# A change to a kernel

A Trainium2 kernel in raw Bass. Each change is traced through the code before it is run; then its result is given, and at the end why.

## The inputs

From the reference program:

~~~python
kernel_name = 'mk_prb_d1_jaxref_r4_e2324d'
_drawn_inputs = setup_inputs
def setup_inputs(seed: int=0):
    np.random.seed(seed)
    _w = jnp.asarray
    def _L0_attn_setup():
        import jax, jax.numpy as jnp
        import numpy as np
        import math
        N_HEADS = 16
        DIM = 256
        B, S = (2, 512)
        def _split_heads(x, n_heads):
            b, s, d = x.shape
            dh = d // n_heads
            return x.reshape(b, s, n_heads, dh).transpose(0, 2, 1, 3)
        key = jax.random.key(seed)
        ks = jax.random.split(key, 9)
        std = 0.02
        inp = {'query': jax.random.normal(ks[0], (B, S, DIM), dtype=jnp.float32), 'mask': jnp.ones((B, S), dtype=jnp.int64), 'q_w': jax.random.normal(ks[1], (DIM, DIM), dtype=jnp.float32) * std, 'q_b': jnp.zeros((DIM,), dtype=jnp.float32), 'k_w': jax.random.normal(ks[2], (DIM, DIM), dtype=jnp.float32) * std, 'k_b': jnp.zeros((DIM,), dtype=jnp.float32), 'v_w': jax.random.normal(ks[3], (DIM, DIM), dtype=jnp.float32) * std, 'v_b': jnp.zeros((DIM,), dtype=jnp.float32), 'out_w': jax.random.normal(ks[4], (DIM, DIM), dtype=jnp.float32) * std, 'out_b': jnp.zeros((DIM,), dtype=jnp.float32)}
        return inp
    _L0_attn_in = _L0_attn_setup()
    def _L0_ffn_setup():
        import jax, jax.numpy as jnp
        import numpy as np
        FP8_MAX = 448.0
        def quant_fp8(x):
            amax = jnp.max(jnp.abs(x)).astype(jnp.float32)
            scale = jnp.minimum(FP8_MAX / jnp.maximum(amax, 1e-12), FP8_MAX)
            x_fp8 = jnp.clip(x * scale, -FP8_MAX, FP8_MAX).astype(jnp.float8_e4m3fn)
            return (x_fp8, 1.0 / scale)
        key = jax.random.key(seed)
        k1, k2, k3 = jax.random.split(key, 3)
        B, S, IN, OUT = (4, 2048, 256, 256)
        input = jax.random.normal(k1, (B, S, IN), dtype=jnp.float32)
        bound = 1.0 / np.sqrt(IN)
        weight = jax.random.uniform(k2, (OUT, IN), dtype=jnp.float32, minval=-bound, maxval=bound)
        bias = jax.random.uniform(k3, (OUT,), dtype=jnp.float32, minval=-bound, maxval=bound)
        return {'input': input, 'weight': weight, 'bias': bias}
    _L0_ffn_in = _L0_ffn_setup()
    _d = {'L0_attn_query': _L0_attn_in['query'], 'L0_attn_mask': _L0_attn_in['mask'], 'L0_attn_q_w': _L0_attn_in['q_w'], 'L0_attn_q_b': _L0_attn_in['q_b'], 'L0_attn_k_w': _L0_attn_in['k_w'], 'L0_attn_k_b': _L0_attn_in['k_b'], 'L0_attn_v_w': _L0_attn_in['v_w'], 'L0_attn_v_b': _L0_attn_in['v_b'], 'L0_attn_out_w': _L0_attn_in['out_w'], 'L0_attn_out_b': _L0_attn_in['out_b'], 'L0_ffn_weight': _L0_ffn_in['weight'], 'L0_ffn_bias': _L0_ffn_in['bias']}
    _x0 = _d['L0_attn_query']
    _d['L0_attn_query'] = jax.random.normal(jax.random.fold_in(jax.random.key(seed), 1), (1, 4096, 256), dtype=_x0.dtype)
    del _x0
    return _d
def setup_inputs(seed=0):
    import zlib
    import numpy as np
    out = dict(_drawn_inputs(seed))
    spreads = {'L0_attn_q_b': (0.0, 0.8),
     'L0_attn_k_b': (0.0, 0.8),
     'L0_attn_v_b': (0.0, 0.316),
     'L0_attn_out_b': (0.0, 0.1)}
    factors = {'L0_attn_q_w': 8.0, 'L0_attn_k_w': 8.0, 'L0_attn_v_w': 8.0}
    for name, (base, spread) in spreads.items():
        noise = np.random.default_rng([zlib.crc32(name.encode()), seed]).standard_normal(out[name].shape)
        drawn = base * np.exp(spread * noise) if base else spread * noise
        out[name] = jnp.asarray(drawn.astype(out[name].dtype))
    for name, factor in factors.items():
        out[name] = (out[name] * factor).astype(out[name].dtype)
    return out
~~~

## The kernel

This version passes the check below. Parts that the changes do not touch are left out, as marked.

~~~python
from contextlib import ExitStack
import concourse.bass as bass
from concourse import mybir
ALU = mybir.AluOpType
ACT = mybir.ActivationFunctionType
AX = mybir.AxisListType
F32 = mybir.dt.float32
BF16 = mybir.dt.bfloat16
F16 = mybir.dt.float16
I32 = mybir.dt.int32
P = 128
HEADS = 16
# ... lines 13 to 19 left out
PARTS = 2
Q_TERMS = (0, 0, 1)
K_TERMS = (0, 1, 0)
TERMS = len(Q_TERMS)
GROUPS = 2
GROUP = 64
# ... lines 26 to 43 left out
WIDE = 2
BUFS = 3
RING = 16
VCOLS = 32
def program(nc, x, wq, bq, wk, bk, wv, bv, wo, bo, wf, bf, out):
    _, S, D = x.shape
    DH = D // HEADS
    KD = D // P
    NT = S // P
    CHUNK = 512
    CT = CHUNK // P
    NCH = S // CHUNK
    QB = 4
    UQ = QB * CHUNK
    UNITS = S // UQ
    KT = S // P
    STEPS = UNITS * KT
    UT = UQ // P
    KROWS = TERMS * DH
    STACK = KROWS + PARTS
    UG = UQ // GROUPS
    GT = UG // P
    LOADS = 16 * GROUPS * TERMS
    BLOCKS = P // (PARTS * UT)
    ROW_LOADS = 16 * PARTS * QB
    ALL_ROW_LOADS = 16 * GROUPS * PARTS * BLOCKS
# ... lines 70 to 73 left out
    D_AT = (8, 17, 29, 37, 46, 55)
    MAX_AT = 25
    LATE_D_AT = ((4, 13, 25, 37, 45, 55), (4, 13, 25, 36, 45, 54))
    LATE_MAX_AT = 21
    LATE_AT = (33, 63)
# ... lines 79 to 84 stand in the diff
    HE, HD = UNITS * AE, UNITS * D_BLOCKS
    SLOTS = RING // WIDE
    SAMPLED = VCOLS
    KEY_TILES = P // VCOLS
    SCALE = float(DH) ** -0.5
# ... lines 90 to 100 stand in the diff
    with ExitStack() as ctx:
        def sb(name, shape, dt=F32):
            return ctx.enter_context(nc.sbuf_tensor(name, shape, dt))
        def sem(name):
            return ctx.enter_context(nc.semaphore(name))
        x_all = sb("x_all", [P, NT, D])
        xn_all = sb("xn_all", [P, NT, D])
        ctxT = xn_all.rearrange("p t d -> p (t d)").rearrange("p (k u t x) -> p k u t x", k=KD, u=UNITS, t=UT)
        ctx_out = [sb(f"ctx_out{i}", [P, CHUNK]) for i in range(UNITS)]
        v_all = sb("v_all", [P, NT, D])
# ... lines 111 to 131 left out
        v_st = sb("v_st", [P, KT, VCOLS])
        probs = sb("probs", [P, RING * CHUNK])
        xnT_words = KD * CHUNK
        xnT = [probs[:, n * xnT_words:(n + 1) * xnT_words].rearrange("p (k c) -> p k c", k=KD) for n in range(NCH)]
# ... lines 136 to 153 left out
        o_junk = sb("o_junk", [P, CHUNK])
# ... lines 155 to 164 left out
        parts = [part_words[:, i * PARTS * CHUNK:(i + 1) * PARTS * CHUNK].rearrange("p (a c) -> p a c", a=PARTS)
                 for i in range(4)]
# ... lines 167 to 177 left out
        banks = ctx.enter_context(nc.psum_tensor("banks", [P, 8, CHUNK], F32))
        misc = banks[:, 7, :]
        x_in = [sem(f"x_in{i}") for i in range(5)]
        q_scaled = sem("q_scaled")
        w_in = {n: sem(f"w_in_{n}") for n in "qkvof"}
# ... lines 183 to 185 left out
        fills = sem("fills")
# ... lines 187 to 201 left out
        xT_ready = sem("xT_ready")
        xT_saved = sem("xT_saved")
# ... lines 204 to 216 left out
        lo_done = sem("lo_done")
        parts_saved = [sem(f"parts_saved{i}") for i in range(4)]
        v_mm = sem("v_mm")
        v_done = sem("v_done")
# ... lines 221 to 277 left out
        class Pass:
            def __init__(self, tag, full):
# ... lines 280 to 289 left out
                self.misc_full = sem(f"{tag}_misc_full")
                self.misc_free = sem(f"{tag}_misc_free")
                self.row_ready = sem(f"{tag}_row_ready")
                self.max_half = sem(f"{tag}_max_half")
                self.chain = sem(f"{tag}_chain")
# ... lines 295 to 301 left out
                self.links_0 = 0 if full else self.max_links
                self.max_jobs = UT * (S // CHUNK) if full else 1
# ... lines 304 to 310 stand in the diff
                    self.places_before.append(self.places_before[-1] + lay.places)
                    self.takes_before.append(self.takes_before[-1] + len(lay.takes))
# ... lines 313 to 324 stand in the diff
                return self.places_before[h * UNITS + u]
            def take_0(self, h, u):
                if self.full:
                    return h * self.head_takes + (u * len(self.layouts[0].takes) + D_0)
                return D_0 + self.takes_before[h * UNITS + u]
        SAVES, CTX_0, D_0 = 16 * QB, 1, 1
        first = Pass("a", False)
        second = Pass("b", True)
        LO_0, SAVED_0, V_0 = 4, 16, 4
        CONSTS, FILLS = 4, 4
# ... lines 335 to 338 left out
        def bank_of(o, par):
# ... lines 340 to 345 stand in the diff
            else:
                o, par, i = 1 - (i - LATE // 2) // (LATE // 4), 1, i % (LATE // 4)
            return o, 2 * (i // 2) + par, i % 2
# ... lines 349 to 369 left out
        def span(start, count):
            return slice(start, start + count) if isinstance(start, int) else bass.ds(start, count)
# ... lines 372 to 375 left out
        def load_q(eng, c, head, u):
            rows = bass.ds(head * DH, DH)
            for i_term, i in enumerate(Q_TERMS):
                src = q_dram[i, rows, u * UQ:(u + 1) * UQ].rearrange("r (c g x) -> g r c x", g=GROUPS,
                                                                     x=UG // CT)
                for g in range(GROUPS):
                    at = g * GROUP + i_term * DH
                    eng.dma_start(q_st[at:at + DH, u * UG:(u + 1) * UG].rearrange("r (c x) -> r c x", x=UG // CT),
                                 src[g]).then_inc(c.q_in[u], 16)
# ... lines 385 to 416 left out
        def _(sp):
            wn = {"q": wq, "k": wk, "v": wv, "o": wo, "f": wf}
            def load_w(n):
                sp.dma_start(w_sb[n][:, :, :], wn[n].rearrange("(k p) n -> p k n", p=P)).then_inc(w_in[n], 16)
            def load_x(t0, t1, s):
                sp.dma_start(x_all[:, t0:t1, :], x_v[:, t0:t1, :]).then_inc(s, 16)
            for t in range(0, CT, 2):
                load_x(t, t + 2, x_in[0])
            load_w("q")
            load_w("k")
# ... lines 427 to 434 stand in the diff
                sp.sem_inc(s, n)
            for i in range(4):
                sp.sem_inc(parts_saved[i], SAVED_0)
            for c in (first, second):
# ... lines 439 to 442 left out
                sp.sem_inc(c.ctx_ready, CTX_0)
# ... lines 444 to 467 stand in the diff
                for i_term, i in enumerate(K_TERMS):
                    for g in range(GROUPS):
                        at = g * GROUP + i_term * DH
                        sp.dma_start(k_st[at:at + DH, cols], k_dram[i, rows, cols]
                                     ).then_inc((*c.k_in, c.k_first)[piece], 16)
            def load_rows(c, u, count):
                sp.wait_ge(c.row_ready, count)
                for i in range(PARTS):
                    for g in range(GROUPS):
                        at = g * GROUP + KROWS + i
                        for j in range(QB // GROUPS):
                            r0 = (QB // GROUPS * g + j) * PARTS * UT + i * UT
                            to = q_st[at:at + 1, u * UG + j * CHUNK:u * UG + (j + 1) * CHUNK]
                            sp.dma_start(to.rearrange("o (t x) -> o t x", x=PARTS * UT), neg_row[r0:r0 + UT, :]
                                         ).then_inc(c.row_in[u], 16)
            def load_all_rows(c, u, count):
                sp.wait_ge(c.row_ready, count)
                for i in range(PARTS):
                    for g in range(GROUPS):
                        at, r0 = g * GROUP + KROWS + i, i * UT + g * GT
                        to = q_st[at:at + 1, u * UG:(u + 1) * UG].rearrange("o (t b x) -> o b t x", t=GT, x=PARTS * UT)
                        for b in range(BLOCKS):
                            first_row = b * PARTS * UT + r0
                            sp.dma_start(to[:, b], neg_row[first_row:first_row + GT, :]).then_inc(c.row_in[u], 16)
            def save_context(c, h, u):
# ... lines 493 to 495 left out
                for qb in range(QB):
                    cols = slice(qb * VCOLS, (qb + 1) * VCOLS)
# ... lines 498 to 502 left out
            def load_first_head(c):
                load_k(c, 0, 2)
                for u in range(2):
                    load_k(c, 0, u)
# ... lines 507 to 524 stand in the diff
            def load_late(n):
                for slot in range(len(LATE_AT)):
                    o, chunk, part = late_item(n * len(LATE_AT) + slot)
                    at = chunk * CHUNK + part * LATE_COLS
                    sp.dma_start(late_x[:, slot], xnT_dram[:, :, at:at + LATE_COLS]).then_inc(late_x_in[slot], 16)
            def save_late(n):
                for slot in range(len(LATE_AT)):
                    i = n * len(LATE_AT) + slot
                    o, chunk, part = late_item(i)
                    buf, saved = late_parts[i % LATE_BUFS], late_saved[i % LATE_BUFS]
                    sp.wait_ge(late_ready, i + 1)
                    at = chunk // 2 * CHUNK + chunk % 2 * UQ
                    for a in range(PARTS):
                        rows = (q_dram, k_dram)[o][a, P:2 * P, at:at + CHUNK]
                        if o:
                            sp.dma_start(rows[:, part * LATE_COLS:(part + 1) * LATE_COLS], buf[:, a, :]).then_inc(saved, 16)
# ... lines 541 to 553 left out
            def attend(c):
# ... lines 555 to 558 left out
                for h in range(HEADS):
# ... lines 560 to 573 left out
                        for i in scales_loaded(h, 0):
                            share_reciprocals(sp, i)
# ... lines 576 to 613 stand in the diff
                    n = again * GROUPS_OUT + i
                    if not again and i == FLAG_AT + 1:
# ... lines 616 to 635 left out
        def _(pool):
# ... lines 637 to 641 left out
            constant(pool.memset(ident[:, :], 0.0))
            constant(pool.affine_select(out=ident[:, :], in_=ident[:, :], compare_op=ALU.not_equal, fill=1.0, base=0,
# ... lines 644 to 662 stand in the diff
                    for b in range(2):
                        t0 = g * CT + 2 * b
# ... lines 665 to 677 left out
        def _(act):
# ... lines 679 to 682 left out
            def copy_turned(n):
                for k in range(KD):
                    act.wait_ge(turned, n * 2 + (k + 1))
# ... lines 686 to 692 stand in the diff
            root(0)
            copy_turned(0)
            act.wait_ge(scale_ready, 2)
            root(1)
            for n in range(NCH):
                if n % 2 == 0 and 0 < n < NCH - 2:
                    root(n // 2 + 2)
                if n == NCH - 2:
# ... lines 701 to 709 stand in the diff
                    copy_turned(n + 1)
# ... lines 711 to 714 left out
            act.wait_ge(xT_saved, 16 * NCH)
            def attend(c):
                def exps(h, a):
                    u = a // AE
                    lay = c.layout(h, u)
# ... lines 720 to 750 left out
        def _(dve):
# ... lines 752 to 770 left out
            LN_LINKS, LN_GROUPS = 8, NT // 8 + 1
            ln_links = [0]
            def ln_step(ins):
                ln_links[0] += 1
# ... lines 775 to 783 stand in the diff
            scale_links = [0]
# ... lines 785 to 788 left out
            def largest_weights():
                dve.wait_ge(qk_bias_in, 16 * 2)
                dve.tensor_reduce(w_max[:, 2:4], qk_bias[:, :, :], AX.X, ALU.max, apply_absolute_value=True)
                for i, n in enumerate("qk"):
                    dve.wait_ge(w_in[n], 16)
                    last = dve.tensor_reduce(w_max[:, i:i + 1], w_sb[n][:, :, :], AX.XY, ALU.max,
                                             apply_absolute_value=True)
                last.then_inc(w_max_ready, 1)
# ... lines 797 to 830 left out
            def normalise_rows(g):
                w = len(tiles_of(g))
                rows = [ln[:, i, 0:w] for i in range(6)]
                even, odd = stats[:, 0:w, 0:3], stats[:, 0:w, 3:6]
                dve.tensor_tensor(rows[1], even[:, :, 1], odd[:, :, 1], ALU.add)
                dve.tensor_tensor(rows[2], even[:, :, 1], odd[:, :, 1], ALU.subtract)
                ln_step(dve.tensor_tensor(rows[3], even[:, :, 2], odd[:, :, 2], ALU.add))
                dve.tensor_scalar(rows[5], rows[1], 0.5, None, ALU.mult)
                dve.tensor_tensor(rows[4], rows[2], rows[2], ALU.mult)
                ln_step(dve.tensor_scalar(rows[3], rows[3], 1.0 / D, EPS, ALU.mult, ALU.add))
                dve.scalar_tensor_tensor(out=rows[0], in0=rows[4], scalar=0.25, in1=rows[3],
                                         op0=ALU.mult, op1=ALU.add).then_inc(var_ready, 1)
                if g == 0:
                    largest_weights()
                dve.wait_ge(root_ready, g + 1)
                ln_step(dve.reciprocal(rows[2], rows[1]))
                ln_step(dve.tensor_tensor(rows[3], rows[2], rows[2], ALU.mult))
                ln_step(dve.tensor_tensor(rows[3], rows[3], rows[0], ALU.mult))
                ln_step(dve.tensor_scalar(rows[3], rows[3], -0.5, 1.5, ALU.mult, ALU.add))
                ln_step(dve.tensor_tensor(rows[4], rows[2], rows[3], ALU.mult))
                for i, t in enumerate(tiles_of(g)):
                    last = dve.tensor_scalar(xn_all[:, t, :], x_all[:, t, :], ln[:, 5, i:i + 1],
                                             ln[:, 4, i:i + 1], ALU.subtract, ALU.mult)
                last.then_inc(xn_first if g == 0 else xn_ready, 1)
                if g == 0:
                    share_largest()
                    part_scales()
                    scale_weights()
                assert ln_links[0] == (g + 1) * LN_LINKS
            def remainders(n):
                for o in range(2):
                    buf = parts[buffer_of(o, n % 2)]
                    dve.wait_ge(hi_done, n * 2 + (o + 1))
                    dve.scalar_tensor_tensor(out=buf[:, 1, :], in0=bank_of(o, n % 2), scalar=qk_bias[:, o, 0:1],
                                             in1=buf[:, 0, :], op0=ALU.add, op1=ALU.subtract).then_inc(lo_done, 1)
# ... lines 866 to 872 stand in the diff
            dve.wait_ge(fills, 1)
            dve.memset(v_st[:, :, DH:DH + 1], 1.0).then_inc(fills, 1)
            dve.memset(k_st[:, :].bitcast(F32), TWO_ROW_WEIGHTS).then_inc(fills, 1)
            dve.memset(q_st[:, :].bitcast(F32), TWO_HEADROOMS).then_inc(fills, 1)
# ... lines 877 to 882 left out
            def largest_of_x(g):
                link(dve.tensor_reduce(amax[:, 0, g:g + 1], xn_all[:, g * 8:(g + 1) * 8, :], AX.XY, ALU.max,
                                       apply_absolute_value=True))
            def largest():
                dve.wait_ge(w_in["f"], 16)
# ... lines 888 to 904 stand in the diff
                make_scale(1)
# ... lines 906 to 923 left out
            def attend(c):
                MAX_LINKS, SUM_LINKS, HEAD_LINKS = c.max_links, c.sum_links, c.head_links
# ... lines 926 to 941 left out
                def turned_maxima(ins, taken, count, link0):
                    ins.then_inc(taken, 1)
                    dve.wait_ge(taken, count)
                    chain(dve.tensor_reduce(mcol[:, :], o_junk.rearrange("p (t k) -> p t k", t=UT), AX.X, ALU.max),
                          link0 + 1)
                    minus_maxima(link0 + 1)
# ... lines 948 to 978 left out
                def take_sums(h, u, link0):
                    dve.wait_ge(c.pv_done, h * STEPS + (PV_0 + (u + 1) * KT))
                    if c.full:
                        dve.wait_ge(c.ctx_ready, h * UNITS + (u + CTX_0))
                        dve.transpose(o_sb[:, :], banks[:, 6, :]).then_inc(c.acc_free, 1)
                        dve.wait_ge(c.acc_free, h * 2 + (u + 1 + ACC_0))
                        return
                    if h:
                        dve.wait_ge(ctx_saved[u], h * 2 * SAVES)
                    chain(dve.tensor_copy(o_sb[:, :], banks[:, 6, :]), link0 + 1)
                    dve.scalar_tensor_tensor(out=ctx_out[u][:, :], in0=banks[:, 7, :], scalar=1.0, in1=o_sb[:, :],
                                             op0=ALU.mult, op1=ALU.add, accum_out=o_inf[:, span(h * 2 + u, 1)]
                                             ).then_inc(c.ctx_ready, 1)
                    dve.wait_ge(c.ctx_ready, h * UNITS + (u + 1 + CTX_0))
                    dve.sem_inc(c.acc_free, 1)
                def block_at(h, u, n):
                    return h * (UNITS * D_BLOCKS) + (u * D_BLOCKS + n)
                def d_block(h, u, n):
# ... lines 997 to 1022 left out
                    if n >= 2:
                        dve.wait_ge(c.pv_done, h * STEPS + (PV_0 + u * KT + lay.sum_at[D_PAIRS[n - 2][0]] + 1))
                    dve.scalar_tensor_tensor(out=d_probs.bitcast(I32)[:, to], in0=horner[:, :], scalar=CURVE_SCALE,
                                             in1=words[:, :], op0=ALU.mult, op1=ALU.add).then_inc(c.d_ready, 1)
                def normalise(h, u, link0):
                    sums = o_sb[:, :].rearrange("p (t v) -> p t v", v=VCOLS)
                    chain(dve.reciprocal(rden[:, :], sums[:, :, DH]), link0 + 1)
                    chain(dve.tensor_tensor(sums[:, :, 0:DH], sums[:, :, 0:DH],
                                            rden[:, :].unsqueeze(2).to_broadcast([P, UT, DH]), ALU.mult), link0 + 2)
# ... lines 1032 to 1045 stand in the diff
                    dve.wait_ge(xq_in, h * 16 + 16)
                    dve.wait_ge(c.d_ready, block_at(h + 1, 0, 0))
# ... lines 1048 to 1056 left out
                def unit_sampled(h, u, lk):
# ... lines 1058 to 1074 left out
                    if n == 0:
                        weight_scales()
# ... lines 1077 to 1083 stand in the diff
                        unit_sampled(h, u, lk)
                        lk = lk + (MAX_LINKS + SUM_LINKS)
                def sums(h, u, link0):
                    take_sums(h, u, link0)
                    normalise(h, u, link0)
                def head_full(h):
                    lk = h * HEAD_LINKS
# ... lines 1091 to 1098 left out
                    sums(h, 1, lk + (2 * MAX_LINKS + SUM_LINKS))
                if c.full:
                    with dve.Fori(0, HEADS) as h:
                        head_full(h)
# ... lines 1103 to 1109 stand in the diff
                for i, g in enumerate(OUT_ORDER):
# ... lines 1111 to 1149 left out
        def _(pe):
# ... lines 1151 to 1157 left out
            def turn(n):
                pe.wait_ge(xn_ready, n // 2 + 1)
                turn_tiles(n)
# ... lines 1161 to 1167 stand in the diff
                return xT.rearrange("f (i j p) -> f j i p", i=CT, j=QB) if o == 0 else xT
            def project(n):
                for o in range(2):
                    pe.wait_ge(lo_done, n * 2 + (LO_0 - 4 + o + 1))
                    for k in range(KD):
                        last = pe.matmul(bank_of(o, n % 2), w_sb["qk"[o]][:, k, 0:P],
                                         chunk_columns(xnT[n][:, k, :], o), start=(k == 0), stop=(k == KD - 1))
                    last.then_inc(qk_done, 1)
            def project_v(n):
                for b in range(2):
                    pe.wait_ge(v_done, n * 2 + (V_0 - 2 + b + 1))
                    for j in range(2):
                        for k in range(KD):
                            t = 2 * b + j
                            last = pe.matmul(banks[:, 6 + b, j * D:(j + 1) * D],
                                             xnT[n][:, k, t * P:(t + 1) * P], w_sb["v"][:, k, :],
                                             start=(k == 0), stop=(k == KD - 1))
                    last.then_inc(v_mm, 1)
            pe.wait_ge(xn_first, 1)
# ... lines 1187 to 1198 stand in the diff
                        pe.wait_ge(c.max_half, halves)
                    rows = slice(g * GROUP, g * GROUP + KROWS)
                    for j in range(QB // GROUPS):
                        at, to = v * UG + j * CHUNK, VCOLS * (QB // GROUPS * g + j)
                        last = pe.matmul(banks[to:to + SAMPLED, bank, :], k_st[rows, 0:SAMPLED], q_st[rows, at:at + CHUNK],
                                         start=True, stop=True, tile_position=(g * GROUP, to))
                    last.then_inc(done if g else c.max_half, 1)
                def all_max_jobs(h, v):
                    for s in (c.q_in[v], c.k_first, *c.k_in):
                        pe.wait_ge(s, h * LOADS + LOADS)
# ... lines 1209 to 1274 left out
                def late_projection(h, u, p, slot):
# ... lines 1276 to 1280 left out
                    for k in range(KD):
                        x_cols = late_x[:, slot, k, :]
                        last = pe.matmul(banks[:, bank_at(h, u, p), 0:LATE_COLS], late_w[:, o, k, :],
                                         x_cols if o else x_cols.rearrange("f (i j p) -> f j i p", i=CT // 2, j=QB),
                                         start=(k == 0), stop=(k == KD - 1))
                    last.then_inc(c.st_done, 1)
                def weighted_sum(h, u, at):
                    lay = c.layout(h, u)
# ... lines 1289 to 1294 stand in the diff
                    for j in range(QB // WIDE):
                        if (kt, j) in D_PAIRS:
                            n = D_PAIRS.index((kt, j))
                            pe.wait_ge(c.d_ready, h * HD + (u * D_BLOCKS + n + 1))
                            src = d_probs[:, n % 2 * HALF:(n % 2 + 1) * HALF]
                        else:
# ... lines 1301 to 1303 left out
                            src = probs[:, slot:slot + WIDE * CHUNK]
# ... lines 1305 to 1328 left out
                def last_sums(h):
                    lay = c.layout(h, UNITS - 1)
# ... lines 1331 to 1333 left out
                def sampled_heads():
                    for h in range(HEADS):
# ... lines 1336 to 1341 stand in the diff
                                    maximum_scores(h, u, p)
# ... lines 1343 to 1356 left out
                if c.full:
# ... lines 1358 to 1369 stand in the diff
            def outputs(c, again):
                for i, g in enumerate(OUT_ORDER):
# ... lines 1372 to 1376 left out
                    for b in range(2):
# ... lines 1378 to 1383 left out
                        last.then_inc(ffn_done, 1)
# ... lines 1385 to 1388 left out
                    for b in range(2):
                        pe.wait_ge(out_ready, n * 2 + (b + 1))
                        for j in range(2):
                            for k in range(KD):
                                t = g // UNITS * CT + 2 * b + j
                                last = pe.matmul(banks[:, 2 + b, j * D:(j + 1) * D],
# ... lines 1395 to 1401 stand in the diff
            pe.wait_ge(flag_ready, 1)
            ok = pe.value_load(flag[0:1, 0:1], min_val=0, max_val=P)
            with pe.If(ok < P):
# ... lines 1405 to 1407 left out
                pe.wait_ge(second.misc_free, second.all_jobs)
# ... lines 1409 to 1432 left out
~~~

## The check

Each version is built for the chip and then run in the instruction-level simulator with its race detector on. The run must end, and the outputs must be finite and agree with the reference within bounds. A version can fail by a data race, a semaphore race, a deadlock, NaN or inf, wrong values, a read of memory that it has not written, or a refusal by the build. The simulator fills memory that was never written with NaN and refuses most reads of bytes that still belong to an earlier tile.

## Change 1, to the kernel above

~~~diff
--- before.py
+++ after.py
@@ -79,6 +79,8 @@
     LATE_UNITS = 16
     LATE = LATE_UNITS * len(LATE_AT)
     LATE_COLS = CHUNK // 2
+    LAST_D_AT = (8, 17, 28, 36, 45, 54)
+    CHUNK_AT = (*range(0, NCH, 2), *range(1, NCH, 2))
     LATE_BUFS = 4
     HALF = 2 * CHUNK
     AE = PAIRS - D_BLOCKS
@@ -90,11 +92,10 @@
     UNIT = LOG2E * FRACTION
     NORM = float(D) ** 0.5
     TO_EXP = SCALE / QK_SCALE
-    NH1 = HEADS + 1
     assert HEADROOM / TO_EXP / ROW_WEIGHT == HEADROOM_ROW
     assert (KD, UNITS, DH, KROWS, RING % WIDE, GROUPS, WIDE) == (2, 2, 16, 48, 0, 2, 2)
-    q_dram = nc.dram_tensor("q_parts", [PARTS, NH1 * DH, S], F16, kind="Internal").ap()
-    k_dram = nc.dram_tensor("k_parts", [PARTS, NH1 * DH, S], F16, kind="Internal").ap()
+    q_dram = nc.dram_tensor("q_parts", [PARTS, HEADS * DH, S], F16, kind="Internal").ap()
+    k_dram = nc.dram_tensor("k_parts", [PARTS, HEADS * DH, S], F16, kind="Internal").ap()
     den_dram = nc.dram_tensor("denominators", [KD, UNITS, HEADS // KD, UQ], F32, kind="Internal").ap()
     rden_dram = nc.dram_tensor("reciprocals", [KD, UNITS, HEADS // KD, UQ], F32, kind="Internal").ap()
     xnT_dram = nc.dram_tensor("xnT_copy", [P, KD, S], F32, kind="Internal").ap()
@@ -304,7 +305,7 @@
                 self.all_jobs = HEADS * UNITS * self.max_jobs if full else 1
                 self.layouts = [Layout(D_AT)] if full else [
                     [Layout(LATE_D_AT[u], LATE_MAX_AT, LATE_AT) for u in range(UNITS)],
-                    [Layout(D_AT, MAX_AT) for u in range(UNITS)]]
+                    [Layout(D_AT, MAX_AT) for u in range(UNITS)], [None, Layout(LAST_D_AT)]]
                 self.places_before, self.takes_before = [0], [0]
                 for n in range(0 if full else HEADS * UNITS):
                     lay = self.layout(n // UNITS, n % UNITS)
@@ -313,12 +314,13 @@
                 self.head_places = UNITS * self.layouts[0].places if full else None
                 self.head_takes = UNITS * len(self.layouts[0].takes) if full else None
                 self.all_takes = HEADS * self.head_takes if full else self.takes_before[-1]
-                lays = self.layouts if full else self.layouts[0] + self.layouts[1]
+                lays = self.layouts if full else self.layouts[0] + self.layouts[1] + self.layouts[2][1:]
                 self.summed = [max(lay.summed[half] for lay in lays) for half in range(2)]
             def layout(self, h, u):
                 if self.full:
                     return self.layouts[0]
-                return self.layouts[0 if h * UNITS + u < LATE_UNITS else 1][u]
+                n = h * UNITS + u
+                return self.layouts[0 if n < LATE_UNITS else 2 if n == HEADS * UNITS - 1 else 1][u]
             def place_0(self, h, u):
                 if self.full:
                     return h * self.head_places + u * self.layouts[0].places
@@ -340,6 +342,7 @@
             return banks[:, 2 + 2 * par + o, :]
         def buffer_of(o, par):
             return 2 * par + o
+        FIRST_Q, FIRST_MAX = 5, 6
         def late_item(i):
             if i < LATE // 2:
                 o, par, i = i % 2, 0, i // 2
@@ -427,8 +430,11 @@
             for i, b in enumerate((bq, bk)):
                 sp.dma_start(qk_bias[:, i, :], b.rearrange("(k p) -> p k", p=P),
                              allow_slow_non_contiguous=True).then_inc(qk_bias_in, 16)
-            load_x(CT, 8, x_in[1])
-            load_x(8, 16, x_in[2])
+            def load_chunks(positions, s):
+                for m in positions:
+                    load_x(CHUNK_AT[m] * CT, (CHUNK_AT[m] + 1) * CT, s)
+            load_chunks((1,), x_in[1])
+            load_chunks((2, 3), x_in[2])
             for s, n in ((lo_done, LO_0), (v_done, V_0),
                          (y_done, 2), (res_done, 2), (out_ready, 2),
                          (out_saved[0], OUT_0), (out_saved[1], OUT_0)):
@@ -444,24 +450,24 @@
             load_w("v")
             for i in range(2):
                 sp.dma_start(bv_sb[:, i, :], bv.partition_broadcast(P)).then_inc(v_bias_in, 16)
-            load_x(16, 24, x_in[3])
-            load_x(24, 32, x_in[4])
+            load_chunks((4, 5), x_in[3])
+            load_chunks((6, 7), x_in[4])
             load_w("f")
             load_w("o")
             for t, b in ((bo_sb, bo), (bf_sb, bf)):
                 for i in range(2):
                     sp.dma_start(t[:, i, :], b.partition_broadcast(P)).then_inc(of_bias_in, 16)
-            def save_parts(n, outputs):
+            def save_parts(m):
+                n = CHUNK_AT[m]
                 cols = span(n // 2 * CHUNK + n % 2 * UQ, CHUNK)
-                for o in outputs:
-                    sp.wait_ge(lo_done, n * 2 + (LO_0 + o + 1))
-                    buf, saved = parts[buffer_of(o, n % 2)], parts_saved[buffer_of(o, n % 2)]
-                    dram = (q_dram, k_dram)[o][:, :, cols].rearrange("a r c -> r a c")
-                    sp.dma_start(dram[0:P], buf[:, :, :]).then_inc(saved, 16)
-                    sp.dma_start(dram[HEADS * DH:NH1 * DH], buf[0:DH, :, :]).then_inc(saved, 16)
-            def save_turned(n):
-                sp.wait_ge(xT_ready, n * 2 + 2)
-                sp.dma_start(xnT_dram[:, :, span(n * CHUNK, CHUNK)], xnT[n]).then_inc(xT_saved, 16)
+                for o in range(2):
+                    sp.wait_ge(lo_done, m * 2 + (LO_0 + o + 1))
+                    i = buffer_of(o, m % 2)
+                    sp.dma_start((q_dram, k_dram)[o][:, 0:P, cols].rearrange("a r c -> r a c"), parts[i][:, :, :]
+                                 ).then_inc(parts_saved[i], 16)
+            def save_turned(m):
+                sp.wait_ge(xT_ready, m * 2 + 2)
+                sp.dma_start(xnT_dram[:, :, span(CHUNK_AT[m] * CHUNK, CHUNK)], xnT[m]).then_inc(xT_saved, 16)
             def load_k(c, head, piece):
                 rows = bass.ds(head * DH, DH)
                 cols = (slice(P, S // 2), slice(S // 2, S), slice(0, P))[piece]
@@ -507,18 +513,20 @@
                     load_q(sp, c, 0, u)
             def save_second(n):
                 save_parts(n, n // 2, n % 2, 1)
-            for n in range(NCH - 1):
-                save_turned(n)
-                save_parts(n, (0, 1))
-            sp.wait_ge(fills, FILLS)
-            sp.wait_ge(parts_saved[buffer_of(1, 0)], SAVED_0 + 32 * (NCH // 2))
-            load_k(first, 0, 2)
-            load_k(first, 0, 0)
-            save_turned(NCH - 1)
-            save_parts(NCH - 1, (0, 1))
-            load_rows(first, 0, 1)
+            for m in range(NCH):
+                save_turned(m)
+                save_parts(m)
+                if m == FIRST_Q - 1:
+                    sp.wait_ge(fills, FILLS)
+                    for par in range(2):
+                        sp.wait_ge(parts_saved[buffer_of(1, par)], SAVED_0 + 16 * (NCH // 4))
+                    load_k(first, 0, 2)
+                    load_k(first, 0, 0)
+                if m == FIRST_MAX - 1:
+                    load_rows(first, 0, 1)
             for o in range(2):
-                sp.wait_ge(parts_saved[buffer_of(o, 1)], SAVED_0 + 32 * (NCH // 2))
+                for par in range(2):
+                    sp.wait_ge(parts_saved[buffer_of(o, par)], SAVED_0 + 16 * (NCH // 2))
             load_k(first, 0, 1)
             load_q(sp, first, 0, 1)
             sp.wait_ge(xT_saved, 16 * NCH)
@@ -576,38 +584,43 @@
                     sp.wait_ge(c.st_done, end_0)
                     if not c.full:
                         unit_end(h, 0)
-                    load_q(sp, c, nxt, 0)
+                    if nxt < HEADS:
+                        load_q(sp, c, nxt, 0)
                     if not c.full:
                         sp.wait_ge(xq_used, h + 1)
                         half_cols = xnT_dram.rearrange("p k s -> p (k s)")
                         sp.dma_start(xq, half_cols[:, bass.ds(h * CHUNK, CHUNK)]).then_inc(xq_in, 16)
                     sp.wait_ge(c.st_done, end_0 + (last.first_read + 1))
-                    load_k(c, nxt, 2)
+                    if nxt < HEADS:
+                        load_k(c, nxt, 2)
                     save_context(c, h, 0)
                     if not c.full:
                         if h == HEADS - 1:
                             load_dens(sp, 1, 0)
-                        load_rows(c, 0, h * 2 + 3)
+                        if nxt < HEADS:
+                            load_rows(c, 0, h * 2 + 3)
                         if h == HEADS - 1:
                             save_reciprocals(sp, 1, 0)
                         for i in scales_loaded(h, 1)[0:2]:
                             share_reciprocals(sp, i)
                     sp.wait_ge(c.st_done, end_0 + (last.half_0_read + 1))
-                    load_k(c, nxt, 0)
+                    if nxt < HEADS:
+                        load_k(c, nxt, 0)
                     if not c.full:
                         for i in scales_loaded(h, 1)[2:]:
                             share_reciprocals(sp, i)
                     sp.wait_ge(c.st_done, end_0 + last.places)
                     if not c.full:
                         unit_end(h, 1)
-                    load_k(c, nxt, 1)
-                    load_q(sp, c, nxt, 1)
+                    if nxt < HEADS:
+                        load_k(c, nxt, 1)
+                        load_q(sp, c, nxt, 1)
                     save_context(c, h, 1)
                 for u in range(2):
-                    sp.wait_ge(c.q_in[u], LOADS * NH1)
-                    sp.wait_ge(c.k_in[u], LOADS * NH1)
-                sp.wait_ge(c.k_first, LOADS * NH1)
-                sp.wait_ge(c.row_in[0], ALL_ROW_LOADS * HEADS if c.full else ROW_LOADS * NH1)
+                    sp.wait_ge(c.q_in[u], LOADS * HEADS)
+                    sp.wait_ge(c.k_in[u], LOADS * HEADS)
+                sp.wait_ge(c.k_first, LOADS * HEADS)
+                sp.wait_ge(c.row_in[0], (ALL_ROW_LOADS if c.full else ROW_LOADS) * HEADS)
             def outputs(again):
                 ok = None
                 for i, g in enumerate(OUT_ORDER):
@@ -644,19 +657,23 @@
                                         pattern=[[-1, P]], channel_multiplier=1))
             constant(pool.memset(ones[:, :], 1.0))
             constant(pool.memset(ones_rows[:, :], 1.0))
+            def copy_values(c, h, half):
+                rows = slice(half * (KT // 2), (half + 1) * (KT // 2))
+                src = v_all.rearrange("p (c u i) d -> p u c i d", u=UNITS, i=CT)[:, half]
+                pool.tensor_copy(v_st[:, rows, 0:DH].rearrange("p (c i) d -> p c i d", i=CT),
+                                 src[:, :, :, bass.ds(h * DH, DH)]).then_inc(c.v_in[half], 1)
             RMAX = bass.bass_isa.ReduceOp.max
+            pool.wait_ge(fills, FILLS)
+            for half in range(2):
+                pool.wait_ge(v_done, V_0 + NCH * (half + 1))
+                copy_values(first, 0, half)
             pool.wait_ge(amax_ready, 1)
             pool.partition_all_reduce(amax_all[:, :], amax[:, :, 7], P, RMAX).then_inc(amax_shared, 1)
-            pool.wait_ge(v_done, V_0 + 2 * NCH)
-            pool.wait_ge(fills, FILLS)
             def attend(c):
-                with pool.Fori(0, HEADS) as h:
+                with pool.Fori(0 if c.full else 1, HEADS) as h:
                     for half in range(2):
                         pool.wait_ge(c.pv_done, h * STEPS + (PV_0 - STEPS) + KT + c.summed[half])
-                        rows = slice(half * (KT // 2), (half + 1) * (KT // 2))
-                        src = v_all.rearrange("p (c u i) d -> p u c i d", u=UNITS, i=CT)[:, half]
-                        pool.tensor_copy(v_st[:, rows, 0:DH].rearrange("p (c i) d -> p c i d", i=CT),
-                                         src[:, :, :, bass.ds(h * DH, DH)]).then_inc(c.v_in[half], 1)
+                        copy_values(c, h, half)
             def outputs(again):
                 for i, g in enumerate(OUT_ORDER):
                     n = again * GROUPS_OUT + i
@@ -686,7 +703,7 @@
                     act.activation(xnT[n][:, k, :], banks[:, k, :], ACT.Copy).then_inc(xT_ready, 1)
             def high(n, o):
                 i = buffer_of(o, n % 2)
-                act.wait_ge(parts_saved[i], n // 2 * 32 + SAVED_0)
+                act.wait_ge(parts_saved[i], n // 2 * 16 + SAVED_0)
                 act.wait_ge(qk_done, n * 2 + (o + 1))
                 act.activation(parts[i][:, 0, :], bank_of(o, n % 2), ACT.Identity, bias=qk_bias[:, o, 0:1]
                                ).then_inc(hi_done, 1)
@@ -701,9 +718,10 @@
                     act.wait_ge(consts, CONSTS)
                     act.activation(table_pad[:, :], ones[:, :], ACT.Exp)
                 for o in range(2):
-                    if n == NCH - 1 and o == 0:
+                    if n == FIRST_Q and o == 0:
                         act.wait_ge(fills, FILLS)
-                        act.wait_ge(parts_saved[buffer_of(0, 0)], SAVED_0 + 32 * (NCH // 2))
+                        for par in range(2):
+                            act.wait_ge(parts_saved[buffer_of(0, par)], SAVED_0 + 16 * (NCH // 4))
                         load_q(act, first, 0, 0)
                     high(n, o)
                 if n < NCH - 1:
@@ -775,9 +793,10 @@
                 ins.then_inc(ln_chain, 1)
                 dve.wait_ge(ln_chain, ln_links[0])
             def tiles_of(g):
-                return range(g * CT, (g + 1) * CT) if g < 2 else range((g - 1) * 8, g * 8)
+                positions = (g,) if g < 2 else (2 * (g - 1), 2 * g - 1)
+                return [CHUNK_AT[m] * CT + j for m in positions for j in range(CT)]
             def row_stats(g):
-                dve.wait_ge(x_in[g], 16 * (CT // 2) if g == 0 else 16)
+                dve.wait_ge(x_in[g], 16 if g == 1 else 32)
                 for i, t in enumerate(tiles_of(g)):
                     last = dve.bn_stats(stats[:, i, :], x_all[:, t, :])
                 ln_step(last)
@@ -866,7 +885,7 @@
             def values(n):
                 for b in range(2):
                     dve.wait_ge(v_mm, n * 2 + (b + 1))
-                    dve.tensor_tensor(v_all[:, bass.ds(n * CT + 2 * b, 2), :],
+                    dve.tensor_tensor(v_all[:, span(CHUNK_AT[n] * CT + 2 * b, 2), :],
                                       banks[:, 6 + b, :].rearrange("p (t d) -> p t d", t=2), bv_sb[:, :, :],
                                       ALU.add).then_inc(v_done, 1)
             dve.memset(v_st[:, :, :], 0.0).then_inc(fills, 1)
@@ -888,17 +907,6 @@
                 dve.tensor_reduce(amax[:, 0, 7:8], amax[:, 0, 0:4], AX.X, ALU.max)
                 dve.tensor_reduce(amax[:, 1, 7:8], wf_flat, AX.X, ALU.max, apply_absolute_value=True
                                   ).then_inc(amax_ready, 1)
-            for n in range(NCH):
-                if n % 2 == 0 and n < NCH - 2:
-                    row_stats(n // 2 + 2)
-                    normalise_rows(n // 2 + 2)
-                    links[0] = LN_LINKS * (n // 2 + 3)
-                remainders(n)
-                if n < NCH - 1:
-                    values(n)
-                for g in {4: (0,), 5: (1, 2), 6: (3,)}.get(n, ()):
-                    largest_of_x(g)
-            assert links[0] == LN_LINKS * LN_GROUPS + NCH // 2
             def weight_scales():
                 dve.wait_ge(amax_shared, 1)
                 make_scale(0)
@@ -1032,14 +1040,26 @@
                     dve.wait_ge(ctx_saved[u], h * SAVES + all_rows(KD - 1, u))
                     dve.transpose(ctx_out[u][:, :], o_sb[:, :]).then_inc(c.ctx_ready, 1)
                 if not c.full:
-                    dve.wait_ge(c.misc_full, 1)
-                    turned_maxima(dve.transpose(o_junk[:, :], banks[:, 0, :]), c.misc_free, 1, 0)
-                    values(NCH - 1)
+                    for m in range(NCH):
+                        if m % 2 == 0 and m < NCH - 2:
+                            row_stats(m // 2 + 2)
+                            normalise_rows(m // 2 + 2)
+                            links[0] = LN_LINKS * (m // 2 + 3)
+                        if m == FIRST_MAX:
+                            dve.wait_ge(c.misc_full, 1)
+                            turned_maxima(dve.transpose(o_junk[:, :], banks[:, 0, :]), c.misc_free, 1, 0)
+                        remainders(m)
+                        if m == NCH - 1:
+                            largest_of_x(3)
+                        values(m)
+                        if NCH - 4 <= m < NCH - 1:
+                            largest_of_x(m - (NCH - 4))
+                    assert links[0] == LN_LINKS * LN_GROUPS + NCH // 2
                     largest()
                 def quantise_part(h):
                     if h == 0:
                         for i in range(4):
-                            dve.wait_ge(parts_saved[i], SAVED_0 + 32 * (NCH // 2))
+                            dve.wait_ge(parts_saved[i], SAVED_0 + 16 * (NCH // 2))
                     if h == HEADS * 3 // 4:
                         for i in range(LATE_BUFS):
                             dve.wait_ge(late_saved[i], 16 * PARTS * LATE // LATE_BUFS)
@@ -1077,7 +1097,7 @@
                         quantise_weight()
                     if u:
                         quantise_part(h)
-                    take_sums(h, u, lk + MAX_LINKS)
+                    take_sums(h, u, lk + (MAX_LINKS if lay.max_at is not None else 0))
                 def head_sampled(h):
                     lk = h * HEAD_LINKS + c.links_0
                     for u in range(UNITS):
@@ -1103,7 +1123,7 @@
                 else:
                     for h in range(HEADS):
                         head_sampled(h)
-                dve.wait_ge(c.chain, HEADS * HEAD_LINKS + c.links_0)
+                dve.wait_ge(c.chain, HEADS * HEAD_LINKS)
                 dve.wait_ge(c.ctx_ready, HEADS * UNITS + CTX_0)
             def outputs(again):
                 ok = None
@@ -1161,7 +1181,7 @@
             def turn_tiles(n):
                 for k in range(KD):
                     for j in range(CT):
-                        last = pe.transpose(banks[:, k, j * P:(j + 1) * P], xn_all[:, n * CT + j, k * P:(k + 1) * P],
+                        last = pe.transpose(banks[:, k, j * P:(j + 1) * P], xn_all[:, CHUNK_AT[n] * CT + j, k * P:(k + 1) * P],
                                             ident[:, :])
                     last.then_inc(turned, 1)
             def chunk_columns(xT, o):
@@ -1187,12 +1207,6 @@
             turn_tiles(0)
             pe.wait_ge(q_scaled, 2)
             pe.wait_ge(w_in["v"], 16)
-            for n in range(NCH):
-                pe.wait_ge(xT_ready, n * 2 + 2)
-                project(n)
-                if n < NCH - 1:
-                    turn(n + 1)
-                    project_v(n)
             def attend(c):
                 def max_part(bank, v, g, done, halves):
                     if g:
@@ -1289,6 +1303,8 @@
                     kt = lay.sum_rows[at]
                     if at == 0:
                         pe.wait_ge(c.acc_free, h * UNITS + (u + ACC_0))
+                        if not c.full and h == 0 and u == 0:
+                            pe.wait_ge(v_done, V_0 + 2 * NCH)
                     for half in range(2):
                         if u == 0 and at == min(lay.sum_at[row] for row in range(half * (KT // 2), (half + 1) * (KT // 2))):
                             pe.wait_ge(c.v_in[half], h + 1)
@@ -1336,6 +1352,8 @@
                         for u in range(UNITS):
                             for p, pair in enumerate(c.layout(h, u).order):
                                 arrivals(h, u, p)
+                                if h == 0 and u == 0 and p == 2:
+                                    project_v(NCH - 1)
                                 if h == 0 and u == 0 and 0 < p < 3:
                                     pe.wait_ge(lo_done, LO_0 + 2 * NCH - 2 * (2 - p))
                                 if pair is None:
@@ -1358,12 +1376,20 @@
                     with pe.Fori(0, HEADS) as h:
                         full_head(h)
                 else:
-                    pe.wait_ge(c.q_in[0], LOADS)
-                    pe.wait_ge(c.k_first, LOADS)
-                    for g in range(GROUPS):
-                        max_part(0, 0, g, c.misc_full, 1)
-                    project_v(NCH - 1)
-                    pe.wait_ge(c.misc_free, 1)
+                    for m in range(NCH):
+                        pe.wait_ge(xT_ready, m * 2 + 2)
+                        if m == FIRST_MAX:
+                            pe.wait_ge(c.q_in[0], LOADS)
+                            pe.wait_ge(c.k_first, LOADS)
+                            for g in range(GROUPS):
+                                max_part(0, 0, g, c.misc_full, 1)
+                        project(m)
+                        if m == FIRST_MAX:
+                            pe.wait_ge(c.misc_free, 1)
+                        if m < NCH - 1:
+                            turn(m + 1)
+                            project_v(m)
+                    pe.wait_ge(w_in["o"], 16)
                     sampled_heads()
                 pe.wait_ge(c.exp_done, EXP_0 + HEADS * HE)
                 pe.wait_ge(c.d_taken, D_0 + c.all_takes)
@@ -1395,7 +1421,6 @@
                                                  ctxT[:, k, u, t, :], w_sb["o"][:, k, :],
                                                  start=(k == 0), stop=(k == KD - 1))
                         last.then_inc(proj_done, 1)
-            pe.wait_ge(w_in["o"], 16)
             attend(first)
             pe.wait_ge(xq_used, HEADS + 1)
             outputs(first, 0)
~~~

### Trace

1. The hunks, in order.
- Constants: `LAST_D_AT`, and `CHUNK_AT` = (0,2,4,6,1,3,5,7) for NCH = 8.
- `q_dram`, `k_dram`: NH1·DH = 272 rows become 256.
- `Pass`: a third layout pair `[None, Layout(LAST_D_AT)]`, used for n = 31 only.
- `FIRST_Q` = 5, `FIRST_MAX` = 6.
- SP: x loads in chunk order; `save_parts` sends one DMA per buffer; first-head loads move forward; `nxt < HEADS` guards; final waits lose one head.
- Pool: `copy_values` for head 0 goes before the reduce; the sampled loop starts at 1.
- ACT: `high` waits in steps of 16; `load_q` at n = 5.
- DVE: `tiles_of`, `row_stats`, `values` use `CHUNK_AT`; the chunk loop moves into `attend`, with maxima at m = 6.
- PE: `turn_tiles` uses `CHUNK_AT`; project loop inside `attend`; max job in banks 0 at m = 6; `project_v(7)` at p == 2; `w_in["o"]` wait moved.

2. x loads. Chunk 0 is loaded by two DMAs on `x_in[0]` (range(0, 4, 2)): 32. `load_chunks((1,), x_in[1])` gives 16, (2,3) gives 32, (4,5) and (6,7) give 32 each. `row_stats` waits `16 if g == 1 else 32`: g = 0:32, 1:16, 2..4:32. `tiles_of(2)` = positions (2,3), g = 3: (4,5), g = 4: (6,7). These match the loads. The waits take full totals, so no partial count is read as complete.

3. Turning. `turn(n)` waits `xn_ready >= n // 2 + 1`: turn(1) needs 1 (g = 1), turn(2), turn(3) need 2 (g = 2), turn(6), turn(7) need 4 (g = 4). Group g holds positions 2g-2 and 2g-1 from g = 2 on, and group 1 holds position 1, so it holds. `turn_tiles(n)` reads tiles of `CHUNK_AT[n]`, written by that group.

4. Saves. Position m writes chunk n = CHUNK_AT[m] at column `n // 2 * CHUNK + n % 2 * UQ`. m = 0..3 gives n = 0,2,4,6: columns 0, 512, 1024, 1536, hence the first 2048 columns, unit 0. m = 4..7 gives the second half. Buffer index is `2 * (m % 2) + o`, each used for 4 positions. One DMA each of 16: the buffer total is SAVED_0 + 64 = 16 + 16·(NCH // 2). `high(n, o)` waits `n // 2 * 16 + SAVED_0`: at m = 2 it waits 32, one prior save. One save is in flight per buffer, because `high` for the next use waits for the full previous count. At m = 5 ACT waits `SAVED_0 + 16 * 2` = 48 on buffers 0 and 2, i.e. q of m = 0..3 saved. Can 48 be met by other increments? The next save of buffer 0 (m = 4) raises it only after high(4) waited for 48. No mixing occurs.

5. ACT at n = 5 issues `load_q(act, first, 0, 0)`. It reads q_dram columns 0..2047, rows 0..15, saved by then. On SP after m = 4 the waits are on buffers 1 and 3 for 48, so k columns 0..2047 are saved. `load_k` piece 2 reads 0..127 and piece 0 reads 128..2047. Both lie in the first half. Closed.

6. Does SP's order stall? SP m = 4 waits `xT_ready` 10 and lo_done for m = 4, then `fills`. The four memsets on DVE stand before `attend`, at the old place before the loop. `load_rows(first, 0, 1)` runs after save_parts(5) and waits `row_ready >= 1`. That comes from DVE `turned_maxima` at m == FIRST_MAX, which follows `remainders(5)`, `values(5)` and `row_stats`/`normalise_rows` of m = 4 or earlier. It needs `misc_full`, from PE at m = 6 after `xT_ready >= 14` and q_in[0], k_first. q_in[0] comes from ACT at n = 5, k_first from SP after m = 4. PE reaches m = 6 after project(5), turn(6), project_v(5). xT_ready 14 comes from ACT `copy_turned(6)` at the end of n = 5. The max job does not depend on SP after m = 5. No cycle.

7. Bank use at m = 6. The max part writes `banks[..., 0, :]`, all four row groups 0..127. Bank 0 holds turned data k = 0; the `xT_ready >= 14` wait says ACT copied both banks of position 6. DVE transposes bank 0 and increments `misc_free`; PE waits for it before `turn(7)` writes bank 0. Between, `project(6)` uses banks 2 and 3. Its `lo_done` wait is 12 + LO_0 - 4 + o + 1 = 13 + o, counted with the initial 4: remainders through position 4. Two positions back, same parity bank. The DVE having reached m = 6 is not required. Good.

8. The max job reads q_st and k_st rows 0..KROWS of each group. `k_st[rows, 0:128]` comes from piece 2, whose count is LOADS = 96: 3 terms × 2 groups × 16. `q_in[0]` likewise. `tile_position=(g * GROUP, to)` uses row tiles 0 and 64. The code orders g = 1 after `c.max_half` ≥ halves = 1. The two row tiles write different quadrants of the bank, partitions 0..63 and 64..127, so they do not collide, and that wait orders them besides.

9. Where do probs overlap? xnT[n] are slices of probs: `xnT_words` = 1024, 8 chunks fill 8192 = RING × CHUNK. `project_v(7)` now runs at p == 2 of head 0, unit 0, inside `sampled_heads`. It reads xnT[7] = probs words 7168..8191, the last of 8 slots of WIDE × CHUNK. Exps write slots 0, 1, 2 first, and ACT waits for `xT_saved` 128 before them. Slot 7 is written only by the eighth exp pair. Slots 0..: xnT[0] was read by project_v(0), complete before the first scores in PE order. For slot 7, the exp needs score position at least 7, which PE issues after project_v at p == 2, and matmuls complete in program order. Closed for slot 7.

10. Which banks do scores at p = 0, 1, 2 write, and does `project_v(7)` collide? It writes banks 6 and 7. Its waits are `v_done >= 14 + V_0 - 2 + b + 1` = 17 + b, meaning 13 + b own additions: position 6 bank read. These come from `values(6)` on DVE. `values(7)` waits v_mm 15, 16. Scores use pairs of banks; the wait `0 < p < 3` for `lo_done` LO_0 + 16 - 2(2 - p) gives 18 at p = 1 and 20 at p = 2. With initial 4, 18 means position 6 remainders done (banks 2, 3), 20 means position 7 (banks 4, 5). So p = 0 takes banks 0, 1, p = 1 banks 2, 3, p = 2 banks 4, 5. Banks 6, 7 belong to the accumulator. `project_v(7)` at p == 2 precedes the `lo_done` wait, so it cannot deadlock on position 7 remainders: DVE order is remainders(7), largest_of_x(3), values(7).

11. Weighted sum: accumulates in banks 6 and 7. The first has `pe.wait_ge(v_done, V_0 + 2 * NCH)` = 20, so values(7) has drained both. If the first sum came before p == 2 the wait would be for itself; the earlier D_AT and the ring imply sums trail scores, but the order tuple is omitted. Pool's copy also requires `v_done` 20 for half 1 and 12 for half 0: `V_0 + NCH * (half + 1)` = 12, 20. Eight additions are positions 0..3, the even chunks. `copy_values` half 0 picks `p (c u i) d` with u = 0: tiles 8c + i, i < 4, i.e. even chunks 0,2,4,6. That matches positions 0..3. Half 1 matches the odd ones. `v_in` counts reach 1 per half.

12. Pool's loop for the first pass starts at 1: at h = 1 it waits `STEPS + PV_0 - STEPS + KT + summed` the same as before. `v_in[half] >= h + 1` = 2 at h = 1. Counts agree. The second pass begins at 0. Its `pv_done` is of a separate Pass; unchanged. The Pool head-0 copies formerly stood after the all-reduce, whose `amax_ready` comes from DVE `largest()`. Now they stand before it. DVE `values(7)` precedes `largest()`, and no DVE step before `largest()` waits for Pool's head-0 copies. No cycle. `fills` ≥ 4 is waited before the copy; the copy writes columns 0..15 and column 16 keeps 1.0.

13. DVE links. `turned_maxima(..., 0)` at m = 6 uses `c.chain` counts from link 0, separate from `links`. Does `chain` share `links`? It is c.chain, while `link` uses ln_chain or its own semaphore. `links[0] = LN_LINKS * (m // 2 + 3)`: m = 0: 24, m = 2: 32, m = 4: 40 = LN_LINKS × LN_GROUPS (5 groups). Afterwards `largest_of_x` is called at m = 7 (3), and at m = 4, 5, 6 (0, 1, 2): four links = NCH // 2. The assertion holds at 44. Is a call at m = 4 after links = 40? Yes, normalise for m = 4 stands before it. No later ln_step follows.

14. What does `largest_of_x(g)` read? `xn_all[:, g * 8:(g + 1) * 8]`, tiles 0..31 over all chunks, all normalised by m = 4 (g = 4 is done there). Group 3 of x at m = 7 comes before values(7). Each read is of data DVE wrote, awaited? `turn` aside, the last normalise writes are followed by `remainders(4)` and two `values` additions, and these are separate DVE instructions before largest_of_x(0), with cross-engine waits between. The race detector's view of DVE reads after DVE writes with no wait matters: the tail of normalise_rows only increments `xn_ready`. `largest_of_x(0)` reads tiles 0..7; tiles 4..7 are chunk 1, position 4, normalised in g = 3 at m = 2; tiles 0..3 in g = 0. In g = 4 (m = 4) the tiles are chunks 5 and 7: 20..23 and 28..31. They are read by largest_of_x(2) at m = 6 and (3) at m = 7. Tiles 12..15 and 4..7 were g = 3. Synchronisation for g = 3: g = 4's `ln_step` waits follow. For g = 4: by m = 6 the DVE waits `misc_full`, after PE's turn(6), which waited `xn_ready >= 4`. So g = 4 is ordered before m = 6. Closed.

15. ctxT aliases xn_all, written when contexts are saved. The first context save follows the sums of head 0, unit 0; its lines are partly omitted. `largest_of_x(3)` finishes before any sums by DVE order.

16. `misc_full`/`misc_free` counts: one each, the same as before. SP's waits on `neg_row` are via row_ready. `load_rows` at m = 5 writes q_st rows 48 and 49 of each group. The max job reads rows 0..47 and is complete because row_ready follows it. The row count ROW_LOADS for head 0, then HEADS in total: row h + 1 is loaded when nxt < HEADS, so 1 + 15 = 16. q_in, k_in, k_first also total 16. Matches the final waits.

17. The second pass: are its nxt guards usable? `c.full` heads: `for h in range(HEADS)` in SP shows a Python loop, h = 15 gives nxt = 16, load skipped, totals 16 × LOADS. But the PE in full mode runs `pe.Fori` over `full_head(h)`, whose unit 1 may wait for the next head's loads. `all_max_jobs(h, v)` waits `h * LOADS + LOADS` for its own h. The old code waited `row_in[0]` at ALL_ROW_LOADS × HEADS while q/k were × NH1, so the max jobs of the extra head were never run; own-head waits suffice. The `nxt` definition is omitted.

18. Sampled last head: `max_at` None for n = 31. `take_sums(..., lk + (MAX_LINKS if lay.max_at is not None else 0))`. For the final unit no maxima are taken. Chain before: links_0 = max_links, from the first job; 32 units × (MAX + SUM) minus the last MAX: `HEADS * HEAD_LINKS + links_0 - MAX_LINKS` = HEADS × HEAD_LINKS in the sampled pass; and full has links_0 = 0, giving HEADS × HEAD_LINKS. Consistent.

19. `all_jobs` = 1 for sampled; `lays` now includes `layouts[2][1:]`, avoiding None. `save_second` remains with a four-argument call, evidently unused where printed. `self.layout(h, 1)` for last, and `c.layout(h, 0)` for n = 30 uses layouts[1][0]: fine. Places for the last unit: no None in `order`, so `last.places` is 1 fewer; SP, ACT and PE derive from `places_before`. `minus_maxima` at unit 30 computes maxima for which unit? The job in unit (h, 0) serves (h, 1), the one in unit (h, 1) serves (h+1, 0). The old row waits `h * 2 + 3` for head h + 1 unit 0 are skipped at h = 15: row_ready 1 initial, then job of unit (h, 0) gives 2h + 2, job of unit (h, 1) gives 2h + 3. So the job in unit (h, 1) would serve head h + 1 unit 0. At n = 31 it served the dropped head. But SP issued load_rows(…, 0, 2h+3) before `half_0_read` of unit 1, consistent. Dropping is sound.

20. Unit 1 of head 0, second-half loads. SP after the loop waits all four buffers to 80, then loads k piece 1 and q unit 1. ctx/late stage reads q_dram rows 128..255, written by late saves; head 16 rows 256..271 are no longer addressed since nxt ≥ 16 is guarded. ACT's or another engine's prefetch of head 16 is not printed.

21. `w_in["o"]` wait: moved into the sampled branch of `attend`, before `sampled_heads`, while outputs use it after. SP issues load_w("o") before the saves, so no cycle. `share_largest` on w_max is unchanged. `values` with `span(int, 2)` is legal. The closures `row_stats`, `remainders`, `make_scale` are defined before `attend`; `quantise_part` waits 80 = 16 + 64, correct.

22. DVE m = 6 stall: `remainders(6)` comes after the max wait; PE's project(6) comes after the max job, and PE then waits misc_free from DVE. ACT's `high(6)` needs qk_done of project(6). No cycle. PE p = 0 of scores: `arrivals` needs row_in[0], from load_rows at SP m = 5, and k first halves; banks 0 and 1 after turn(7), which ACT copied: `xT_ready >= 16` at m = 7. SP m = 6 follows load_rows, needing lo_done of 6 from DVE. Of the `high` calls only high(8) would wait back on it, which does not exist; high(7) waits save of position 5, issued before load_rows. Closed.

23. Weighing. No printed line yields a fault. The riskiest new access is `project_v(7)` reading xnT[7] and writing banks 6 and 7 while scores run; PE order before the slot-7 scores and `v_done >= 20` at the first sum close it. Remaining doubt lies in the omitted `arrivals`, layout order and `o_junk`/`mcol` aliases. The forecast is that the version passes.

Verdict before the run: it passes the check (chance of passing: 77 in 100).

### Result

The version passed the check.

## Why change 1 passed

A near version failed with a data race:

~~~text
PsumBankConflict: PSUM bank conflict (core 0): PE WRITE(banks) and the earlier DVE READ(banks) both use PSUM bank 6, partitions 0-31, and nothing orders them: the earlier instruction is DVE instruction #190 and engine PE is only synchronized with DVE instructions through #188.
Prior Instruction I-9834 : DVE TensorTensor wait:S[v_mm]>=15 out=[dt.float32@v_all_set+7168:[[8192, 128], [1, 512]]] in=[dt.float32@banks_set+3072:[[4096, 128], [1, 512]], dt.float32@d_probs_set+1536:[[2048, 128], [1, 512]]] op=AluOpType.add  update:S[v_done]++1
[cut]
~~~

From that version to this one:

~~~diff
--- before.py
+++ after.py
@@ -1098,5 +1098,5 @@
                     if u:
                         quantise_part(h)
-                    take_sums(h, u, lk + MAX_LINKS)
+                    take_sums(h, u, lk + (MAX_LINKS if lay.max_at is not None else 0))
                 def head_sampled(h):
                     lk = h * HEAD_LINKS + c.links_0
@@ -1124,5 +1124,5 @@
                     for h in range(HEADS):
                         head_sampled(h)
-                dve.wait_ge(c.chain, HEADS * HEAD_LINKS + c.links_0)
+                dve.wait_ge(c.chain, HEADS * HEAD_LINKS)
                 dve.wait_ge(c.ctx_ready, HEADS * UNITS + CTX_0)
             def outputs(again):
@@ -1304,4 +1304,6 @@
                     if at == 0:
                         pe.wait_ge(c.acc_free, h * UNITS + (u + ACC_0))
+                        if not c.full and h == 0 and u == 0:
+                            pe.wait_ge(v_done, V_0 + 2 * NCH)
                     for half in range(2):
                         if u == 0 and at == min(lay.sum_at[row] for row in range(half * (KT // 2), (half + 1) * (KT // 2))):
~~~

The weak place is the first weighted sum of head 0. It writes bank 6, which `project_v(NCH - 1)` fills at `p == 2` and DVE's `values(7)` then reads. `pe.wait_ge(c.acc_free, h * UNITS + (u + ACC_0))` carries only the initial value there, and `v_in[0]` follows Pool's copy after `v_done` 12, the even chunks only. Neither covers the last addition.

The line that holds is `pe.wait_ge(v_done, V_0 + 2 * NCH)`: 4 + 16 = 20, reached only when both reads of `values(7)` have completed.

The near version lacks it. Its message names the DVE TensorTensor waiting `v_mm` >= 15, reading `banks_set+3072` (6 × 512, bank 6) and writing `v_all_set+7168` (28 × 256, tile 28, chunk 7). That is `values(7)`, b = 0, DVE instruction #190, while PE is synchronized only through #188. The PE write is likely the first weighted sum; the message does not name it further.

The rule is in the message and in the Trainium skill's PSUM page: accesses by two engines to one bank and quadrant must be ordered. The other two changed lines keep the chain counts right when the last unit takes no maxima; the message does not concern them.

On a chip. No chip run of this version is shown, and a pass in the simulator leaves that open.

The trace in hindsight. The forecast was right. Step 11 decided it: the `v_done` wait of 20 before the first sum. Step 10 had fixed banks 6 and 7 as the shared ones, and step 11 also the Pool counts 12 and 20. Step 18's link count (`HEADS * HEAD_LINKS`) agrees with the final wait.

Steps 9 (probability slots), 11 (scores ahead of sums), 13 (what `chain` counts), 15 (context saves), 19 (`save_second`, `order`) and 20 (other prefetches) leaned on left-out lines. The pass settles them for the simulator run, as it does the doubts in step 23 about `arrivals` and the aliases. The second attention pass sits behind `pe.If(ok < P)`; no printed run shows it taken.

To carry over. When the last step of a prologue is moved into the main loop, check that the first accumulator write into its PSUM banks waits for the evacuating engine's full count; an initial `acc_free` value or a copy of the earlier half does not cover it.
